# A change to a kernel

A Trainium2 kernel in Tile for eight cores. Each change is traced through the code before it is run; then its result is given, and at the end why.

## The inputs

From the reference program:

~~~python
kernel_name = 'mk_adaln_d1_jaxref_r8_5d3679'
~~~

The reference program's inputs, by name, type and shape, before any split over the cores:

~~~text
L0_attn_x: bfloat16 [4, 1024, 256]
L0_attn_ln1_w: bfloat16 [256]
L0_attn_in_proj_w: bfloat16 [4256, 256]
L0_attn_conv_w: bfloat16 [2176, 1, 4]
L0_attn_conv_b: bfloat16 [2176]
L0_attn_A_log: bfloat16 [32]
L0_attn_D_param: bfloat16 [32]
L0_attn_dt_bias: bfloat16 [32]
L0_attn_mnorm_w: bfloat16 [2048]
L0_attn_out_proj_w: bfloat16 [256, 2048]
L0_attn_ln2_w: bfloat16 [256]
L0_attn_mlp_in_w: bfloat16 [2048, 256]
L0_attn_mlp_out_w: bfloat16 [256, 1024]
L0_ffn_weight: bfloat16 [256, 256]
L0_ffn_rram_variation: bfloat16 [256, 256]
L0_c: bfloat16 [4, 256]
L0_wmod: bfloat16 [256, 1536]
~~~

## The kernel

This version passes the check below. Parts that the changes do not touch are left out, as marked.

~~~python
import functools
from concourse import mybir
import concourse.bass as bass
from concourse.libnrt import (
    PhysicalAddress,
    get_dma_mask_from_physical,
    logical_to_physical_core_id,
    TRN2_NUM_CORES_PER_NODE,
)
from concourse.kernels.custom_comms.operand import DstId, remote_transfer
BF = mybir.dt.bfloat16
F32 = mybir.dt.float32
F16 = mybir.dt.float16
ALU = mybir.AluOpType
AF = mybir.ActivationFunctionType
AX = mybir.AxisListType
def input_shard_spec():
    ab = ("core_a", "core_b")
    return {
        "L0_attn_x": (ab, None, None),
        "L0_c": (ab, None),
        "L0_attn_A_log": ("hbm",),
        "L0_attn_D_param": ("hbm",),
        "L0_attn_dt_bias": ("hbm",),
        "L0_attn_mnorm_w": ("hbm",),
        "L0_attn_out_proj_w": (None, "hbm"),
    }
@functools.cache
def _phys(slot):
    return [
        logical_to_physical_core_id(lg, slot, trn_type="TRN2")
        for lg in range(TRN2_NUM_CORES_PER_NODE)
    ]
def _route(arm, rank_to):
    ph = _phys(arm.node_id_4 & 1)
    lg = ph.index(arm.pa.phys)
    dst = ph[lg - lg % 8 + rank_to]
    pa = PhysicalAddress.from_phys(dst)
    return DstId(rid=pa.rid, pnc=pa.pnc), get_dma_mask_from_physical(arm.pa.phys, dst)
def _mask_to(arm, rank_from, rank_to):
    ph = _phys(arm.node_id_4 & 1)
    lg = ph.index(arm.pa.phys)
    base = lg - lg % 8
    return get_dma_mask_from_physical(ph[base + rank_from], ph[base + rank_to])
def _rank(arm):
    ph = _phys(arm.node_id_4 & 1)
    return ph.index(arm.pa.phys) % 8
def kernel(tc, ins, outs):
    nc = tc.nc
    V, S, G, T = nc.vector, nc.scalar, nc.gpsimd, nc.tensor
# ... lines 51 to 54 left out
    ENG = mybir.EngineType
    es = ExitStack()
    with es:
        es.enter_context(tc.manual_schedule(engines={ENG.PE, ENG.Activation, ENG.DVE, ENG.Pool, ENG.SP}))
        P = es.enter_context(tc.sbuf_pool(name="const", bufs=1))
        W1 = es.enter_context(tc.sbuf_pool(name="w1", bufs=1))
        W2 = es.enter_context(tc.sbuf_pool(name="w2", bufs=2))
        W3 = es.enter_context(tc.sbuf_pool(name="w3", bufs=3))
        W4 = es.enter_context(tc.sbuf_pool(name="w4", bufs=3))
        XSP = es.enter_context(tc.sbuf_pool(name="xs", bufs=1))
        PG = es.enter_context(tc.psum_pool(name="pg", bufs=2))
        PX = es.enter_context(tc.psum_pool(name="px", bufs=3))
        PY = es.enter_context(tc.psum_pool(name="py", bufs=2))
        PD = es.enter_context(tc.psum_pool(name="pd", bufs=1))
        def pg(name="pg", dt=F32, n=512):
            return PG.tile([128, n], dt, name=name, tag="pg")
        BLK = [(0, 512), (512, 256), (768, 256)]
        NB = len(BLK)
        x = i_["x"]
        xT = XSP.tile([128, 2, 1024], BF, name="xT", tag="XS2")
        ipw = i_["in_proj_w"]
        wx = P.tile([128, 2, 1024], BF, name="wx")
        wz = P.tile([128, 2, 1024], BF, name="wz")
        wbc = P.tile([128, 2, 128], BF, name="wbc")
        wdt = P.tile([128, 2, 16], BF, name="wdt")
        wmod = XSP.tile([128, 2, 1536], BF, name="wmod", tag="XS3")
        wmv = i_["wmod"][:, :].rearrange("(k p) n -> p k n", p=128)
        hv = P.tile([16, 2], BF, name="hv")
        cw = P.tile([128, 9, 4], BF, name="cw")
        cb = P.tile([128, 9], BF, name="cb")
        cwd, cbd = i_["conv_w"], i_["conv_b"]
        wo = P.tile([128, 8, 256], BF, name="wo")
        wmi = P.tile([128, 2, 2048], BF, name="wmi")
        wmo = P.tile([128, 8, 256], BF, name="wmo")
        wf = W1.tile([128, 2, 256], BF, name="wf")
        wr = W1.tile([128, 2, 256], BF, name="wr")
        xown = [P.tile([128, 2, n // 2], BF, name="xown%d" % i) for i, (_, n) in enumerate(BLK)]
        hown = [P.tile([128, 2, n // 2], BF, name="hown%d" % i) for i, (_, n) in enumerate(BLK)]
        def vecload(name, src, cols, eng):
            t = P.tile([128, cols], BF, name=name)
            eng.dma_start(out=t[:], in_=src.rearrange("(k p) -> p k", p=128))
            return t
# ... lines 97 to 103 left out
        nc.scalar.dma_start(out=cw[:, 8, :], in_=cwd[2048:2176, :, :].rearrange("p o t -> p (o t)"))
        nc.scalar.dma_start(out=cb[:, 8:9], in_=cbd[2048:2176].unsqueeze(1))
        nc.sync.dma_start_transpose(out=wx[:], in_=ipw[bass.ds(q * 1024 + 2048, 1024), :])
        nc.sync.dma_start(out=hv[:, 0:1], in_=i_["A_log"][:].unsqueeze(1))
        nc.sync.dma_start(out=hv[:, 1:2], in_=i_["dt_bias"][:].unsqueeze(1))
        nc.sync.dma_start(
            out=cw[:, 0:8, :],
# ... lines 111 to 119 left out
        onesm = P.tile([128, 128], BF, name="onesm")
        V.memset(onesm[:], 1.0 / 256.0)
        epsc = P.tile([128, 2], F32, name="epsc")
        V.memset(epsc[:, 0:1], 1e-5)
        V.memset(epsc[:, 1:2], 1e-19)
        ident = P.tile([128, 128], BF, name="ident")
# ... lines 126 to 130 left out
        ones1 = P.tile([128, 128], BF, name="ones1")
        V.memset(ones1[:], 1.0)
        caus = P.tile([128, 64], F32, name="caus")
# ... lines 134 to 139 left out
        rmask = P.tile([128, 8, 64], BF, name="rmask")
        G.memset(rmask[:], 1.0)
        G.memset(rmask[:, :, 0:1], 0.0)
        KL8 = P.tile([128, 8, 192], F16, name="KL8")
        MV8 = P.tile([128, 8, 16, 64], F16, name="MV8")
        KL = [KL8[:, 4 * g : 4 * g + 4, :] for g in range(2)]
        MV = [MV8[:, 4 * g : 4 * g + 4, :, :] for g in range(2)]
        mk = P.tile([128, 64], F16, name="mk")
        mt = P.tile([128, 64], F16, name="mt")
        G.memset(mk[96:128, :], -20000.0)
        G.affine_select(out=mk[96:128, :], in_=mk[96:128, :], pattern=[[1, 64]], compare_op=ALU.is_ge,
                        fill=0.0, base=-2, channel_multiplier=-2)
        G.memset(mt[96:128, :], 1.0)
        G.affine_select(out=mt[96:128, :], in_=mt[96:128, :], pattern=[[1, 64]], compare_op=ALU.is_ge,
                        fill=0.0, base=0, channel_multiplier=-2)
        G.affine_select(out=mt[96:128, :], in_=mt[96:128, :], pattern=[[-1, 64]], compare_op=ALU.is_ge,
                        fill=0.0, base=1, channel_multiplier=2)
# ... lines 157 to 161 left out
        mhi = P.tile([128, 1], F32, name="mhi")
        mlo = P.tile([128, 1], F32, name="mlo")
        selr = P.tile([128, 16], F16, name="selr")
        idv = ident[:].rearrange("p (g e h) -> p g e h", e=2, h=16)
        V.tensor_reduce(out=mhi[:], in_=idv[:, :, 0, :], axis=AX.XY, op=ALU.add)
        V.tensor_reduce(out=mlo[:], in_=idv[:, :, 1, :], axis=AX.XY, op=ALU.add)
# ... lines 168 to 179 left out
        xn = P.tile([128, 2, 1024], BF, name="xn")
        xTs = P.tile([128, 2, 4, 8, 2, 64], BF, name="xTs")
        BT = P.tile([128, 1024], BF, name="BT")
        GC = P.tile([128, 2, 1024], BF, name="GC")
        sz = P.tile([128, 8, 1024], BF, name="sz")
        mod = P.tile([128, 12], F32, name="mod")
        ca1 = P.tile([128, 2], F32, name="ca1")
        sc = P.tile([128, 2], BF, name="sc")
        cf = P.tile([128, 2], F32, name="cf")
        def modcols(j0, j1):
            mp = pg("mp")
            for j in range(j0, j1):
                for kt in range(2):
                    T.matmul(
                        mp[:, j : j + 1], lhsT=wmod[:, kt, 128 * j : 128 * j + 128],
                        rhs=sc[:, kt : kt + 1], start=(kt == 0), stop=(kt == 1),
                    )
            V.tensor_copy(out=mod[:, j0:j1], in_=mp[:, j0:j1])
        def f32vec(name, src, cols):
            t = P.tile([128, cols], F32, name=name)
            V.tensor_copy(out=t[:], in_=src)
            return t
        def rsqrt(out, src, scale):
            lv = W1.tile([128, src.shape[-1]], F32, name="lv", tag="lv")
            S.activation(out=lv[:], in_=src, func=AF.Ln, bias=epsc[:, 0:1], scale=scale)
            S.activation(out=out, in_=lv[:], func=AF.Exp, scale=-0.5)
        nrm = [{}, {}]
        def n1(b):
            d = nrm[b]
            tk = slice(512 * b, 512 * b + 512)
            mean = pg("mean")
            for kt in range(2):
                T.matmul(mean[:], lhsT=onesm[:], rhs=xT[:, kt, tk], start=(kt == 0), stop=(kt == 1))
            d["xc"] = xc = W2.tile([128, 2, 512], BF, name="xc", tag="dty")
            d["sq"] = sq = W1.tile([128, 2, 512], BF, name="sq", tag="s%d" % b)
            for kt in range(2):
                V.tensor_tensor(out=xc[:, kt, :], in0=xT[:, kt, tk], in1=mean[:], op=ALU.subtract)
                S.activation(out=sq[:, kt, :], in_=xc[:, kt, :], func=AF.Square)
        def n2(b):
            d = nrm[b]
            xc, sq = d["xc"], d["sq"]
            var = pg("var")
            for kt in range(2):
                T.matmul(var[:], lhsT=onesm[:], rhs=sq[:, kt, :], start=(kt == 0), stop=(kt == 1))
            rs = W2.tile([128, 512], BF, name="rs")
            rsqrt(rs[:], var[:], 1.0)
            V.tensor_tensor(out=xc[:], in0=xc[:], in1=rs[:].unsqueeze(1).to_broadcast([128, 2, 512]), op=ALU.mult)
        def n3(b):
            d = nrm[b]
            xc = d["xc"]
            d["sq2"] = sq2 = W1.tile([128, 2, 512], BF, name="sq2", tag="s%d" % (2 + b))
            d["hT"] = hT = W1.tile([128, 2, 512], BF, name="hT", tag="s%d" % (4 + b))
            for kt in range(2):
                V.tensor_scalar(
                    out=hT[:, kt, :], in0=xc[:, kt, :], scalar1=ca1[:, kt : kt + 1],
                    scalar2=mod[:, kt : kt + 1], op0=ALU.mult, op1=ALU.add,
                )
                S.activation(out=sq2[:, kt, :], in_=hT[:, kt, :], func=AF.Square)
        def n4(b):
# ... lines 239 to 244 left out
            rs2 = W2.tile([128, 512], BF, name="rs2", tag="rs")
# ... lines 246 to 252 left out
        V.tensor_scalar(out=cf[:], in0=c_sb[:], scalar1=-1.0, scalar2=80.0, op0=ALU.mult, op1=ALU.min)
        S.activation(out=cf[:], in_=cf[:], func=AF.Exp)
        n1(0)
        n1(1)
        V.tensor_scalar(out=cf[:], in0=cf[:], scalar1=1.0, scalar2=None, op0=ALU.add)
        V.reciprocal(out=cf[:], in_=cf[:])
        V.tensor_tensor(out=sc[:], in0=cf[:], in1=c_sb[:], op=ALU.mult)
        modcols(0, 4)
        V.tensor_scalar(out=ca1[:], in0=mod[:, 2:4], scalar1=1.0, scalar2=None, op0=ALU.add)
# ... lines 262 to 264 left out
        for w in (wbc, wdt):
            for kt in range(2):
                V.tensor_scalar(out=w[:, kt, :], in0=w[:, kt, :], scalar1=ln1f[:, kt : kt + 1], scalar2=None, op0=ALU.mult)
        wdt8 = P.tile([128, 2, 8, 16], BF, name="wdt8")
        V.tensor_copy(out=wdt8[:], in_=wdt[:].unsqueeze(2).to_broadcast([128, 2, 8, 16]))
        wB2 = P.tile([128, 2, 2, 64], BF, name="wB2")
        wC2 = P.tile([128, 2, 2, 64], BF, name="wC2")
        V.tensor_copy(out=wB2[:], in_=wbc[:, :, 0:64].unsqueeze(2).to_broadcast([128, 2, 2, 64]))
        V.tensor_copy(out=wC2[:], in_=wbc[:, :, 64:128].unsqueeze(2).to_broadcast([128, 2, 2, 64]))
        halo = P.tile([128, 10, 3], BF, name="halo")
        dW = P.tile([128, 10, 4, 128], BF, name="dW", tag="big")
        dup = P.tile([128, 2, 2, 64], BF, name="dup")
        sel16 = P.tile([16, 8, 16], BF, name="sel16")
        cvec = P.tile([128, 5], BF, name="cvec")
        bcf = P.tile([128, 12], F32, name="bcf")
        Alog, dtb = bcf[:, 10:11], bcf[:, 11:12]
        V.tensor_copy(out=dup[:, 0, :, :], in_=ident[:, 0:64].unsqueeze(1).to_broadcast([128, 2, 64]))
        V.tensor_copy(out=dup[:, 1, :, :], in_=ident[:, 64:128].unsqueeze(1).to_broadcast([128, 2, 64]))
        V.tensor_copy(out=sel16[:], in_=ident[0:16, 0:16].unsqueeze(1).to_broadcast([16, 8, 16]))
        V.tensor_copy(out=cvec[:, 0:4], in_=cw[:, 8, :])
        V.tensor_copy(out=cvec[:, 4:5], in_=cb[:, 8:9])
        vp = pg("vp")
        for i in range(2):
            T.matmul(vp[:, 5 * i : 5 * i + 5], lhsT=dup[:, i, :, :].rearrange("p a b -> p (a b)"), rhs=cvec[:], start=True, stop=True)
        T.matmul(vp[:, 10:12], lhsT=sel16[:].rearrange("p a b -> p (a b)"), rhs=hv[:], start=True, stop=True)
        V.tensor_copy(out=bcf[:], in_=vp[:, 0:12])
        cwf = f32vec("cwf", cw[:].rearrange("p a b -> p (a b)"), 36)
        cbf = f32vec("cbf", cb[:, 0:8], 8)
        def conv_w(k, t):
            return bcf[:, 5 * (k - 8) + t : 5 * (k - 8) + t + 1] if k >= 8 else cwf[:, 4 * k + t : 4 * k + t + 1]
        def conv_b(k):
            return bcf[:, 5 * (k - 8) + 4 : 5 * (k - 8) + 5] if k >= 8 else cbf[:, k : k + 1]
        def diag(k, eng=None):
            for t in range(4):
                (eng or V).tensor_scalar(out=dW[:, k, t, :], in0=ident[:], scalar1=conv_w(k, t), scalar2=None, op0=ALU.mult)
        diag(8)
        n4(0)
# ... lines 302 to 305 left out
        Dv = P.tile([128, 8], BF, name="Dv")
        for e in range(2):
            nc.sync.dma_start(
                out=Dv[64 * e : 64 * e + 64, :],
                in_=i_["D_param"][:].rearrange("(k e) -> e k", e=2)[e : e + 1, :].to_broadcast([64, 8]),
            )
        nc.sync.dma_start(out=wmod[:, :, 512:1536], in_=wmv[:, :, 512:1536])
# ... lines 313 to 319 left out
        negA = P.tile([128, 1], F32, name="negA")
        cvn = [0]
        def cvt():
            cvn[0] += 1
            k = cvn[0] % 6
            if k < 3:
                return PX.tile([128, 512], F32, name="cv", tag="dps")
            if k < 5:
                return PY.tile([128, 512], F32, name="cv", tag="yp")
            return PD.tile([128, 512], F32, name="cv", tag="sp")
        def proj(lhs, tk, name):
            p = pg(name)
            for kt in range(2):
                T.matmul(p[:], lhsT=lhs(kt), rhs=xn[:, kt, tk], start=(kt == 0), stop=(kt == 1))
            return p
        def pre(k, b):
            tk = slice(512 * b, 512 * b + 512)
            if k < 8:
                p = proj(lambda kt: wx[:, kt, 128 * k : 128 * k + 128], tk, "pX")
            else:
                w = wB2 if k == 8 else wC2
                p = proj(lambda kt: w[:, kt, :, :].rearrange("p a b -> p (a b)"), tk, "pB")
            U = W4.tile([128, 515], BF, name="U", tag="U")
            if b == 0:
                V.memset(U[:, 0:3], 0.0)
            else:
                V.tensor_copy(out=U[:, 0:3], in_=halo[:, k, :])
            V.tensor_copy(out=U[:, 3:515], in_=p[:])
# ... lines 348 to 350 left out
        def conv(k, b, U):
            p = cvt()
            for t in range(4):
                T.matmul(p[:], lhsT=dW[:, k, t, :], rhs=U[:, t : t + 512], start=(t == 0), stop=(t == 3))
            tk = slice(512 * b, 512 * b + 512)
            if k < 8:
                S.activation(
                    out=xTs[:, b, k % 4, :, k // 4, :], in_=p[:].rearrange("p (c s) -> p c s", s=64),
                    func=AF.Silu, bias=conv_b(k),
                )
            elif k == 8:
                S.activation(out=BT[:, tk], in_=p[:], func=AF.Silu, bias=conv_b(8))
            else:
                S.activation(out=GC[64:128, 0, tk], in_=p[64:128, :], func=AF.Silu, bias=conv_b(9)[64:128, :])
                S.activation(out=GC[0:64, 1, tk], in_=p[0:64, :], func=AF.Silu, bias=conv_b(9)[0:64, :])
        def zpart(b, k):
            tk = slice(512 * b, 512 * b + 512)
            p = proj(lambda kt: wz[:, kt, 128 * k : 128 * k + 128], tk, "pZ")
            S.activation(out=sz[:, k, tk], in_=p[:], func=AF.Silu)
        XS = [None, None]
        def xtrans(b):
            XS[b] = [
                XSP.tile([128, 4, 8, 128], BF, name="XS%d" % (2 * b + a), tag="XS%d" % (2 * b + a)) for a in range(2)
            ]
            for a in range(2):
                nc.sync.dma_start_transpose(
                    out=XS[b][a][:].rearrange("p k c f -> p (k c) f"),
                    in_=xTs[:, b, :, :, :, :].rearrange("p k c a s -> p (k c a s)"),
                )
        dts = [{}, {}]
        def dt1(b):
            d = dts[b]
            tk = slice(512 * b, 512 * b + 512)
            dp = pg("dp")
            for kt in range(2):
                T.matmul(dp[:], lhsT=wdt8[:, kt, :, :].rearrange("p a b -> p (a b)"), rhs=xn[:, kt, tk], start=(kt == 0), stop=(kt == 1))
            d["y"] = y = W2.tile([128, 512], F32, name="dty", tag="dty")
            ay = W1.tile([128, 512], F32, name="day", tag="s%d" % b)
            S.activation(out=y[:], in_=dp[:], func=AF.Relu, bias=dtb)
            S.activation(out=ay[:], in_=dp[:], func=AF.Abs, bias=dtb)
            S.activation(out=ay[:], in_=ay[:], func=AF.Exp, scale=-1.0)
            S.activation(out=ay[:], in_=ay[:], func=AF.Ln, bias=1.0)
            G.tensor_tensor(out=y[:], in0=y[:], in1=ay[:], op=ALU.add)
            d["da"] = da = W1.tile([128, 512], F32, name="dda", tag="s%d" % (4 + b))
            G.tensor_scalar(out=da[:], in0=y[:], scalar1=negA[:], scalar2=-80.0, op0=ALU.mult, op1=ALU.max)
        def dt2(b):
            d = dts[b]
            y = d["y"]
            S.activation(out=y[32:64, :], in_=y[32:64, :], func=AF.Ln, bias=epsc[32:64, 1:2])
        def dt3(b):
            d = dts[b]
            y, da = d["y"], d["da"]
            cum = W1.tile([128, 512], F32, name="cum", tag="s%d" % (2 + b))
            V.tensor_tensor_scan(cum[:], rmask[:].rearrange("p a b -> p (a b)"), da[:], 0.0, op0=ALU.mult, op1=ALU.add)
            G.tensor_scalar(out=y[0:32, :], in0=cum[0:32, :], scalar1=-1.0, scalar2=None, op0=ALU.mult)
            G.tensor_copy(out=y[64:96, :], in_=cum[64:96, :])
            hi = W2.tile([128, 512], F16, name="hi", tag="aX")
            G.tensor_copy(out=hi[0:96, :], in_=y[0:96, :])
            G.tensor_tensor(out=y[0:96, :], in0=y[0:96, :], in1=hi[0:96, :], op=ALU.subtract)
            G.tensor_scalar(out=y[0:96, :], in0=y[0:96, :], scalar1=mlo[0:96, :], scalar2=None, op0=ALU.mult)
            vt = P.tile([128, 512], F16, name="val%d" % b)
            d["v"] = vt
            d["hi"] = hi
        def dt4(b):
            d = dts[b]
            vt, hi, y = d["v"], d["hi"], d["y"]
            V.scalar_tensor_tensor(out=vt[0:96, :], in0=hi[0:96, :], scalar=mhi[0:96, :], in1=y[0:96, :], op0=ALU.mult, op1=ALU.add)
        def fill(g, n=1):
            vt = dts[g // 2]["v"]
            g2 = 4 * (g % 2)
            sl = slice(64 * g2, 64 * g2 + 256 * n)
            G.tensor_copy(out=KL8[0:64, g2 : g2 + 4 * n, 64:128], in_=vt[0:64, sl].rearrange("p (c s) -> p c s", s=64))
            for h in range(16):
                nc.sync.dma_start(
                    out=MV8[64 + h : 96 : 16, g2 : g2 + 4 * n, h, :],
                    in_=vt[64 + h : 96 : 16, sl].rearrange("p (c s) -> p c s", s=64),
                )
        Btok = P.tile([128, 16, 64], BF, name="Btok")
        def gpart(b):
            gps = pg("gps")
            bps = PG.tile([128, 8, 64], BF, name="bps", tag="pg")
            for c8 in range(8):
                c = 8 * b + c8
                ck = slice(64 * c, 64 * c + 64)
                for hf in range(2):
                    T.matmul(
                        gps[64 * hf : 64 * hf + 64, 64 * c8 : 64 * c8 + 64], lhsT=BT[0:64, ck], rhs=GC[0:64, 1, ck],
                        start=True, stop=True, skip_group_check=True,
                    )
            for c8 in range(8):
# ... lines 441 to 446 left out
            for hf in range(2):
                rows = slice(64 * hf, 64 * hf + 64)
                V.tensor_tensor(
                    out=GC[rows, hf, tk].rearrange("p (c s) -> p c s", s=64),
                    in0=gps[rows, :].rearrange("p (c s) -> p c s", s=64),
                    in1=caus[rows, :].unsqueeze(1).to_broadcast([64, 8, 64]), op=ALU.mult,
                )
        Dvf = P.tile([128, 8], F32, name="Dvf")
        dD = P.tile([128, 8, 128], BF, name="dD")
        ln2f = P.tile([128, 2], F32, name="ln2f")
        mnf = P.tile([128, 8], F32, name="mnf")
        cb1 = P.tile([128, 2], F32, name="cb1")
        ga = P.tile([128, 2], F32, name="ga")
        gt = P.tile([128, 2], F32, name="gt")
        scb = P.tile([128, 2, 128], BF, name="scb")
        gbr = P.tile([128, 256], F32, name="gbr")
        wfin = P.tile([128, 2, 256], BF, name="wfin")
        def guard(out, src, tmp):
            V.tensor_scalar(out=tmp, in0=src, scalar1=0.0, scalar2=2.0, op0=ALU.is_ge, op1=ALU.mult)
            V.scalar_tensor_tensor(out=out, in0=src, scalar=-1.0, in1=src, op0=ALU.mult, op1=ALU.max)
            V.tensor_scalar(out=out, in0=out, scalar1=0.25, scalar2=None, op0=ALU.max)
            V.scalar_tensor_tensor(out=out, in0=tmp, scalar=-1.0, in1=out, op0=ALU.add, op1=ALU.mult)
        def late(i):
            if i == 0:
# ... lines 471 to 473 left out
                for k in range(4):
                    V.tensor_scalar(out=dD[:, k, :], in0=ident[:], scalar1=Dvf[:, k : k + 1], scalar2=None, op0=ALU.mult)
            elif i == 1:
                for k in range(4, 8):
                    V.tensor_scalar(out=dD[:, k, :], in0=ident[:], scalar1=Dvf[:, k : k + 1], scalar2=None, op0=ALU.mult)
            elif i == 3:
                modcols(4, 12)
                V.tensor_scalar(out=cb1[:], in0=mod[:, 8:10], scalar1=1.0, scalar2=None, op0=ALU.add)
                guard(ga[:], mod[:, 4:6], gt[:])
                V.tensor_copy(out=scb[:], in_=sc[:].unsqueeze(2).to_broadcast([128, 2, 128]))
            elif i == 4:
# ... lines 485 to 487 left out
                gbt = W1.tile([128, 256], F32, name="gbt", tag="s0")
                gbs = W1.tile([128, 256], F32, name="gbs", tag="s1")
# ... lines 490 to 497 left out
            elif i == 7:
                V.tensor_scalar(out=wmi[:, 0, :], in0=wmi[:, 0, :], scalar1=ln2f[:, 0:1], scalar2=None, op0=ALU.mult)
            elif i == 8:
                V.tensor_scalar(out=wmi[:, 1, :], in0=wmi[:, 1, :], scalar1=ln2f[:, 1:2], scalar2=None, op0=ALU.mult)
        def late_ffn():
            wq = W1.tile([128, 2, 256], F32, name="wq", tag="s4")
            wq2 = W1.tile([128, 2, 256], F32, name="wq2", tag="s5")
            G.tensor_scalar(out=wq[:], in0=wf[:], scalar1=0.2, scalar2=0.6, op0=ALU.is_gt, op1=ALU.mult)
            G.tensor_scalar(out=wq2[:], in0=wf[:], scalar1=-0.2, scalar2=-0.6, op0=ALU.is_lt, op1=ALU.mult)
            G.tensor_tensor(out=wq[:], in0=wq[:], in1=wq2[:], op=ALU.add)
            G.tensor_tensor(out=wq[:], in0=wq[:], in1=wr[:], op=ALU.add)
            return wq
        S.activation(out=negA[:], in_=Alog, func=AF.Exp)
        G.tensor_scalar(out=negA[:], in0=negA[:], scalar1=-1.0, scalar2=None, op0=ALU.mult)
        dt1(0)
        dt1(1)
# ... lines 514 to 516 left out
        order = [8, 9, 0, 4, 1, 5, 2, 6, 3, 7]
        prev = None
        for kt in range(2):
            V.tensor_scalar(out=wx[:, kt, :], in0=wx[:, kt, :], scalar1=ln1f[:, kt : kt + 1], scalar2=None, op0=ALU.mult)
        for i, k in enumerate(order):
            cur = (k, 0, pre(k, 0))
# ... lines 523 to 536 left out
        for kt in range(2):
            V.tensor_scalar(out=wz[:, kt, :], in0=wz[:, kt, :], scalar1=ln1f[:, kt : kt + 1], scalar2=None, op0=ALU.mult)
        prev = None
        for i, k in enumerate(order):
            cur = (k, 1, pre(k, 1))
# ... lines 542 to 553 left out
        V.scalar_tensor_tensor(
            out=wfin[:], in0=wq[:], scalar=-0.5, in1=gbr[:].unsqueeze(1).to_broadcast([128, 2, 256]),
            op0=ALU.mult, op1=ALU.mult,
        )
        gpart(1)
        for k in range(8):
            zpart(1, k)
        hFs = [P.tile([128, 512], F32, name="hF%d" % i) for i in range(2)]
        hG = P.tile([128, 512], F32, name="hG")
        front = {}
        def f_decay(c):
            kl, mv = KL[c // 4 % 2], MV[c // 4 % 2]
            E = W1.tile([128, 2, 512], BF, name="E", tag="s%d" % (c % 3))
            aS = W3.tile([128, 8], F32, name="aS", tag="aS")
            dN = W3.tile([128, 8], F32, name="dN", tag="dN")
            for a in range(2):
                dps = PX.tile([128, 512], F32, name="dps", tag="dps")
                lh = kl[:, c % 4, 64:192] if a == 0 else kl[:, c % 4, 0:128]
                T.matmul(
                    dps[:], lhsT=lh, rhs=mv[:, c % 4, 8 * a : 8 * a + 8, :].rearrange("p a b -> p (a b)"),
                    start=True, stop=True,
                )
                S.activation(out=E[:, a, :], in_=dps[:], func=AF.Exp)
                d63 = dps[:].rearrange("p (j t) -> p j t", t=64)
                so = 64 * a
                S.activation(out=aS[so : so + 64, :], in_=d63[so : so + 64, :, 63], func=AF.Exp)
                so = 64 - so
                S.activation(out=dN[so : so + 64, :], in_=d63[so : so + 64, :, 63], func=AF.Exp)
            front[c] = {"E": E, "aS": aS, "dN": dN}
        def f_mask(c):
            d = front[c]
            ck = slice(64 * c, 64 * c + 64)
            d["M"] = M = W1.tile([128, 2, 8, 64], BF, name="M", tag="s%d" % (3 + c % 2))
            V.tensor_tensor(
                out=M[:], in0=d["E"][:].rearrange("p a (j t) -> p a j t", t=64),
                in1=GC[:, :, ck].unsqueeze(2).to_broadcast([128, 2, 8, 64]), op=ALU.mult,
            )
        def f_scale(c):
            d = front[c]
            if c < 15:
                b, c8 = divmod(c, 8)
                d["aX"] = aX = W2.tile([128, 8, 64], BF, name="aX", tag="aX")
                G.tensor_tensor(
                    out=aX[:].rearrange("p (k e) f -> p k e f", e=2),
                    in0=XS[b][0][:, :, c8, :].rearrange("p k (e f) -> p k e f", e=2),
                    in1=d["aS"][:].rearrange("p (k e) -> p k e", e=2).unsqueeze(3).to_broadcast([128, 4, 2, 64]), op=ALU.mult,
                )
        def chunk_back(c):
            b, c8 = divmod(c, 8)
            d = front.pop(c)
            M, dN = d["M"], d["dN"]
            ck = slice(64 * c, 64 * c + 64)
            if c < 15:
                aX = d["aX"]
                sp = PD.tile([128, 512], F32, name="sp", tag="sp")
                T.matmul(sp[64:128, :], lhsT=Btok[0:64, c, :], rhs=aX[0:64, :, :].rearrange("p a b -> p (a b)"), start=True, stop=True)
                T.matmul(sp[0:64, :], lhsT=Btok[64:128, c, :], rhs=aX[64:128, :, :].rearrange("p a b -> p (a b)"), start=True, stop=True)
                hF = hFs[c % 2]
                if c > 0:
                    G.tensor_tensor(
                        out=hG[:].rearrange("p (j f) -> p j f", f=64), in0=hFs[1 - c % 2][:].rearrange("p (j f) -> p j f", f=64),
                        in1=dN[:].unsqueeze(2).to_broadcast([128, 8, 64]), op=ALU.mult,
                    )
                f_scale(c + 1)
                if c > 0:
                    V.tensor_tensor(out=hF[:], in0=hG[:], in1=sp[:], op=ALU.add)
                else:
                    V.tensor_copy(out=hF[:], in_=sp[:])
                nb, n8 = divmod(c + 1, 8)
                hv4 = hF[:].rearrange("p (k f) -> p k f", f=128)
                V.tensor_copy(out=XS[nb][0][64:128, :, n8, :], in_=hv4[64:128])
                S.activation(out=XS[nb][1][0:64, :, n8, :], in_=hv4[0:64], func=AF.Copy)
            yp = PY.tile([128, 8, 64], F32, name="yp", tag="yp")
            for k in range(8):
                T.matmul(yp[:, k, :], lhsT=dD[:, k, :], rhs=xTs[:, b, k % 4, c8, k // 4, :], start=(k == 0), stop=False, skip_group_check=True)
            for k in range(8):
                a, jj = divmod(k, 4)
                for e in range(2):
                    j = 2 * jj + e
                    T.matmul(
                        yp[64 * e : 64 * e + 64, k, :], lhsT=XS[b][a][:, jj, c8, 64 * e : 64 * e + 64], rhs=M[:, a, j, :],
                        start=False, stop=True, skip_group_check=True,
                    )
            d["yp"] = yp
            return yp
        gd = P.tile([64, 1024], BF, name="gd")
        def chunk_out(c, yp):
            b, c8 = divmod(c, 8)
            ck = slice(64 * c, 64 * c + 64)
            V.tensor_tensor(out=sz[:, :, ck], in0=yp[:], in1=sz[:, :, ck], op=ALU.mult)
        def chunk_sq(c):
            ck = slice(64 * c, 64 * c + 64)
            p = pg("gram")
            for k in range(8):
                T.matmul(p[0:64, 0:64], lhsT=sz[:, k, ck], rhs=sz[:, k, ck], start=(k == 0), stop=(k == 7))
            V.tensor_tensor(out=gd[:, ck], in0=p[0:64, 0:64], in1=ident[0:64, 0:64], op=ALU.mult)
        st = [P.tile([128, 2, 3, n // 2], BF, name="st%d" % i) for i, (_, n) in enumerate(BLK)]
        rv = [P.tile([128, 3, n // 2], BF, name="rv%d" % i) for i, (_, n) in enumerate(BLK)]
        own = [P.tile([128, 3, n // 2], BF, name="own%d" % i) for i, (_, n) in enumerate(BLK)]
        fin = [P.tile([128, n // 256, 256], BF, name="fin%d" % i) for i, (_, n) in enumerate(BLK)]
        gat = [nc.dram_tensor("gat%d" % i, [8, n // 256, 128, 256], BF) for i, (_, n) in enumerate(BLK)]
        def out_o(i, o):
            t0, n = BLK[i]
            p = pg("po")
            for k in range(8):
                T.matmul(p[:, 0:n], lhsT=wo[:, k, 128 * o : 128 * o + 128], rhs=sz[:, k, t0 : t0 + n], start=(k == 0), stop=(k == 7))
            S.activation(out=st[i][:, :, o, :], in_=p[:, 0:n].rearrange("p (u t) -> p u t", u=2), func=AF.Copy)
        def out_ss(i):
            t0, n = BLK[i]
            p = pg("pss")
            T.matmul(p[:, 0:n], lhsT=ones1[0:64, :], rhs=gd[:, t0 : t0 + n], start=True, stop=True)
            V.tensor_copy(out=st[i][:, :, 2, :], in_=p[:, 0:n].rearrange("p (u t) -> p u t", u=2))
        def exchange(i):
            sem = coll.sems[i]
            for arm in tc.SwitchCoreId([ENG.Pool], n=512):
                r = _rank(arm)
                dst, mask = _route(arm, r ^ 1)
                coll.remote_dma_fused(
                    [remote_transfer(dst_ids=[dst], dma_engine_mask=mask, remote_sem=sem.sem,
                                     src=st[i][:, 1 - r % 2, :, :], dst=rv[i][:])]
                )
                coll.wait_inc(sem, bin(_mask_to(arm, r ^ 1, r)).count("1"), acquire=[rv[i][:]])
            nc.sync.dma_start(out=own[i][:], in_=st[i][:, bass.ds(q, 1), :, :].squeeze(1))
        def mm2(p, lhs, rhs, n):
            for kt in range(n):
                T.matmul(p, lhsT=lhs(kt), rhs=rhs(kt), start=(kt == 0), stop=(kt == n - 1))
        def alloc(i):
            flat = XSP.tile([128, 4096], BF, name="pb%d" % i, tag="XS%d" % (1 - i % 2))
            known = {}
            pos = [0]
            def get(name, dt, *shape):
                if i % 2 == 0 and name in ("hg", "ao", "lt", "rsm"):
                    return W1.tile([128, *shape], dt, name=name, tag=name)
                if name not in known:
                    n = 1
                    for k in shape:
                        n *= k
                    n *= 2 if dt == F32 else 1
                    known[name] = flat[:, pos[0] : pos[0] + n]
                    pos[0] += n
                    assert pos[0] <= 4096
                v = known[name]
                v = v.bitcast(F32) if dt == F32 else v
                return v.rearrange("p (a b) -> p a b", a=shape[0]) if len(shape) == 2 else v
            return get
        def post(i):
            m = BLK[i][1] // 2
            al = alloc(i)
            LNE = "natural_log_exp_and_others"
            tot = al("tot", BF, 3, m)
            V.tensor_tensor(out=tot[:], in0=own[i][:], in1=rv[i][:], op=ALU.add)
            rsm = al("rsm", BF, m)
            rsqrt(rsm[:], tot[:, 2, :], 1.0 / 2048.0)
            yield
            xr = al("xr", BF, 2, m)
            V.tensor_tensor(out=xr[:], in0=tot[:, 0:2, :], in1=rsm[:].unsqueeze(1).to_broadcast([128, 2, m]), op=ALU.mult)
            V.tensor_tensor(out=xr[:], in0=xr[:], in1=hown[i][:], op=ALU.add)
            sq = al("sqp", BF, 2, m)
            S.activation(out=sq[:], in_=xr[:], func=AF.Square)
            yield
            p = pg("pv")
            mm2(p[:, 0:m], lambda k: onesm[:], lambda k: sq[:, k, :], 2)
            rsx = al("rsm", BF, m)
            rsqrt(rsx[:], p[:, 0:m], 1.0)
            yield
            xn2 = al("xn2", BF, 2, m)
            V.tensor_tensor(out=xn2[:], in0=xr[:], in1=rsx[:].unsqueeze(1).to_broadcast([128, 2, m]), op=ALU.mult)
            yield
            hg = al("hg", BF, 8, m)
            S.preload_act_table_set("silu_and_others")
            w = 512 // m
            for k0 in range(0, 8, w):
                p1 = pg("pgate")
                p2 = PX.tile([128, 512], F32, name="pup", tag="dps")
# ... lines 728 to 733 left out
                sg = W2.tile([128, 512], BF, name="sg", tag="sg")
# ... lines 735 to 744 left out
            for o in range(2):
                V.scalar_tensor_tensor(
                    out=x1[:, o, :], in0=ao[:, o, :], scalar=ga[:, o : o + 1], in1=xown[i][:, o, :],
                    op0=ALU.mult, op1=ALU.add,
                )
            yield
            p = pg("pmean")
            mm2(p[:, 0:m], lambda k: onesm[:], lambda k: x1[:, k, :], 2)
            xc = al("xc2", BF, 2, m)
            V.tensor_tensor(out=xc[:], in0=x1[:], in1=p[:, 0:m].unsqueeze(1).to_broadcast([128, 2, m]), op=ALU.subtract)
            sq = al("sqp", BF, 2, m)
            S.activation(out=sq[:], in_=xc[:], func=AF.Square)
            yield
            p = pg("pvar")
            mm2(p[:, 0:m], lambda k: onesm[:], lambda k: sq[:, k, :], 2)
            rsl = al("rsm", BF, m)
            rsqrt(rsl[:], p[:, 0:m], 1.0)
            yield
            V.tensor_tensor(out=xc[:], in0=xc[:], in1=rsl[:].unsqueeze(1).to_broadcast([128, 2, m]), op=ALU.mult)
            h2 = al("h2", BF, 2, m)
            for kt in range(2):
                V.tensor_scalar(
                    out=h2[:, kt, :], in0=xc[:, kt, :], scalar1=cb1[:, kt : kt + 1],
                    scalar2=mod[:, 6 + kt : 7 + kt], op0=ALU.mult, op1=ALU.add,
                )
            lt = al("lt", BF, 2, m)
            V.tensor_scalar(out=lt[:], in0=h2[:], scalar1=-0.33, scalar2=None, op0=ALU.is_lt)
            V.tensor_scalar(out=h2[:], in0=h2[:], scalar1=0.33, scalar2=None, op0=ALU.is_gt)
            V.tensor_tensor(out=lt[:], in0=lt[:], in1=h2[:], op=ALU.subtract)
            yield
            p = pg("pf")
            nt = m // 128
            for tt in range(nt):
                o = p[:, 256 * tt : 256 * tt + 256]
                for kt in range(2):
                    T.matmul(o[:, 128 * kt : 128 * kt + 128], lhsT=x1[:, kt, 128 * tt : 128 * tt + 128], rhs=ident[:], start=(tt == 0 and kt == 0), stop=False, skip_group_check=True)
                for kt in range(2):
                    T.matmul(o, lhsT=lt[:, kt, 128 * tt : 128 * tt + 128], rhs=wfin[:, kt, :], start=False, stop=(kt == 1), skip_group_check=True)
            V.tensor_copy(out=fin[i][:], in_=p[:, 0 : 256 * nt].rearrange("p (a b) -> p a b", a=nt))
        def gather(i):
            t0, n = BLK[i]
            nt = n // 256
            sem = coll.sems[NB + i]
            od = outs[0]
            for arm in tc.SwitchCoreId([ENG.Pool, ENG.SP], n=512):
                r = _rank(arm)
                if r:
                    dst, mask = _route(arm, 0)
                    for tt in range(nt):
                        coll.remote_dma_fused(
                            [remote_transfer(dst_ids=[dst], dma_engine_mask=mask, remote_sem=sem.sem,
                                             src=fin[i][:, tt, :], dst=gat[i][r, tt, :, :])]
                        )
                    continue
                cnt = nt * sum(bin(_mask_to(arm, k, 0)).count("1") for k in range(1, 8))
                coll.wait_inc(sem, cnt, acquire=[gat[i][:, :, :, :]])
                nc.sync.dma_start(
                    out=od[0, t0 : t0 + n // 2, :].rearrange("(t p) d -> p t d", p=128), in_=fin[i][:]
                )
                nc.sync.dma_start(
                    out=od[0, t0 + n // 2 : t0 + n, :], in_=gat[i][1, :, :, :].rearrange("t p d -> (t p) d")
                )
                nc.sync.dma_start(
                    out=od[1:4, t0 : t0 + n, :],
                    in_=gat[i][2:8, :, :, :].rearrange("(b u) t p d -> b (u t p) d", u=2),
                )
        S.preload_act_table_set("natural_log_exp_and_others")
        f_decay(0)
        f_mask(0)
        f_scale(0)
        for a, rows in ((0, slice(64, 128)), (1, slice(0, 64))):
            V.memset(XS[0][a][rows, :, 0, :], 0.0)
        f_decay(1)
        coll = es.enter_context(
            tc.collective(
                replica_groups=[list(range(8))],
# ... lines 821 to 823 left out
        gens = {}
        def step(i):
            if i not in gens:
                gens[i] = post(i)
            next(gens[i], None)
        def mid(c):
            if c >= 10:
                step(0)
            if c >= 14:
                step(1)
        def after(c):
            if c == 3:
                fill(2)
            elif c == 7:
                fill(3)
                out_o(0, 0)
            elif c == 8:
                out_ss(0)
                out_o(0, 1)
            elif c == 9:
                exchange(0)
            elif c == 11:
                out_o(1, 0)
            elif c == 12:
                out_ss(1)
                out_o(1, 1)
                step(0)
            elif c == 13:
                exchange(1)
            elif c == 15:
                chunk_sq(15)
                step(1)
            if c >= 10 and c != 12:
                step(0)
        for c in range(16):
            if c + 2 < 16:
                f_decay(c + 2)
            yp = chunk_back(c)
            mid(c)
# ... lines 863 to 866 left out
            chunk_out(c, yp)
            after(c)
        out_ss(2)
        out_o(2, 0)
        out_o(2, 1)
        exchange(2)
        gather(0)
        for _ in range(7):
            step(1)
        gather(1)
        for _ in range(10):
            step(2)
        gather(2)
~~~

## The check

Each version is built for the chip and then run in the instruction-level simulator with its race detector on. The run must end, and the outputs must be finite and agree with the reference within bounds. A version can fail by a data race, a semaphore race, a deadlock, NaN or inf, wrong values, a read of memory that it has not written, or a refusal by the build. The simulator fills memory that was never written with NaN and refuses most reads of bytes that still belong to an earlier tile. Tile gives a tile its slot at its first write; tiles of one tag take their slots in the order in which the code first writes them, while other ready work may be reordered; a deadlock over slots is found when the kernel is built.

## Change 1, to the kernel above

~~~diff
--- before.py
+++ after.py
@@ -59,8 +59,7 @@
         P = es.enter_context(tc.sbuf_pool(name="const", bufs=1))
         W1 = es.enter_context(tc.sbuf_pool(name="w1", bufs=1))
         W2 = es.enter_context(tc.sbuf_pool(name="w2", bufs=2))
-        W3 = es.enter_context(tc.sbuf_pool(name="w3", bufs=3))
-        W4 = es.enter_context(tc.sbuf_pool(name="w4", bufs=3))
+        W4 = es.enter_context(tc.sbuf_pool(name="w4", bufs=5))
         XSP = es.enter_context(tc.sbuf_pool(name="xs", bufs=1))
         PG = es.enter_context(tc.psum_pool(name="pg", bufs=2))
         PX = es.enter_context(tc.psum_pool(name="px", bufs=3))
@@ -328,7 +327,7 @@
                 return PY.tile([128, 512], F32, name="cv", tag="yp")
             return PD.tile([128, 512], F32, name="cv", tag="sp")
         def proj(lhs, tk, name):
-            p = pg(name)
+            p = cvt() if name == "pZ" else pg(name)
             for kt in range(2):
                 T.matmul(p[:], lhsT=lhs(kt), rhs=xn[:, kt, tk], start=(kt == 0), stop=(kt == 1))
             return p
@@ -404,17 +403,18 @@
             V.tensor_tensor_scan(cum[:], rmask[:].rearrange("p a b -> p (a b)"), da[:], 0.0, op0=ALU.mult, op1=ALU.add)
             G.tensor_scalar(out=y[0:32, :], in0=cum[0:32, :], scalar1=-1.0, scalar2=None, op0=ALU.mult)
             G.tensor_copy(out=y[64:96, :], in_=cum[64:96, :])
-            hi = W2.tile([128, 512], F16, name="hi", tag="aX")
-            G.tensor_copy(out=hi[0:96, :], in_=y[0:96, :])
-            G.tensor_tensor(out=y[0:96, :], in0=y[0:96, :], in1=hi[0:96, :], op=ALU.subtract)
+            hi = W4.tile([128, 515], F16, name="hi", tag="U")
+            G.tensor_copy(out=hi[0:96, 0:512], in_=y[0:96, :])
+            G.tensor_tensor(out=y[0:96, :], in0=y[0:96, :], in1=hi[0:96, 0:512], op=ALU.subtract)
             G.tensor_scalar(out=y[0:96, :], in0=y[0:96, :], scalar1=mlo[0:96, :], scalar2=None, op0=ALU.mult)
             vt = P.tile([128, 512], F16, name="val%d" % b)
             d["v"] = vt
             d["hi"] = hi
+            del hi
         def dt4(b):
             d = dts[b]
             vt, hi, y = d["v"], d["hi"], d["y"]
-            V.scalar_tensor_tensor(out=vt[0:96, :], in0=hi[0:96, :], scalar=mhi[0:96, :], in1=y[0:96, :], op0=ALU.mult, op1=ALU.add)
+            V.scalar_tensor_tensor(out=vt[0:96, :], in0=hi[0:96, 0:512], scalar=mhi[0:96, :], in1=y[0:96, :], op0=ALU.mult, op1=ALU.add)
         def fill(g, n=1):
             vt = dts[g // 2]["v"]
             g2 = 4 * (g % 2)
@@ -561,11 +561,11 @@
         hFs = [P.tile([128, 512], F32, name="hF%d" % i) for i in range(2)]
         hG = P.tile([128, 512], F32, name="hG")
         front = {}
+        AHEAD = 3
+        HGV = (10, 11, 14, 15)
         def f_decay(c):
             kl, mv = KL[c // 4 % 2], MV[c // 4 % 2]
             E = W1.tile([128, 2, 512], BF, name="E", tag="s%d" % (c % 3))
-            aS = W3.tile([128, 8], F32, name="aS", tag="aS")
-            dN = W3.tile([128, 8], F32, name="dN", tag="dN")
             for a in range(2):
                 dps = PX.tile([128, 512], F32, name="dps", tag="dps")
                 lh = kl[:, c % 4, 64:192] if a == 0 else kl[:, c % 4, 0:128]
@@ -574,12 +574,20 @@
                     start=True, stop=True,
                 )
                 S.activation(out=E[:, a, :], in_=dps[:], func=AF.Exp)
-                d63 = dps[:].rearrange("p (j t) -> p j t", t=64)
-                so = 64 * a
-                S.activation(out=aS[so : so + 64, :], in_=d63[so : so + 64, :, 63], func=AF.Exp)
-                so = 64 - so
-                S.activation(out=dN[so : so + 64, :], in_=d63[so : so + 64, :, 63], func=AF.Exp)
-            front[c] = {"E": E, "aS": aS, "dN": dN}
+            front[c] = {"E": E}
+        aSs = P.tile([128, 16, 8], F32, name="aSs")
+        dNs = P.tile([128, 16, 8], F32, name="dNs")
+        aXs = {}
+        def f_small(g, n=1):
+            p = PX.tile([128, 2, 4 * n, 8], F32, name="small", tag="dps")
+            for a in range(2):
+                for c in range(4 * n):
+                    cc = 4 * (g % 2) + c
+                    lh = KL8[:, cc, 64:192] if a == 0 else KL8[:, cc, 0:128]
+                    T.matmul(p[:, a, c, :], lhsT=lh, rhs=MV8[:, cc, 8 * a : 8 * a + 8, 63], start=True, stop=True)
+            for a in range(2):
+                for t, so in ((aSs, 64 * a), (dNs, 64 - 64 * a)):
+                    S.activation(out=t[so : so + 64, 4 * g : 4 * g + 4 * n, :], in_=p[so : so + 64, a, :, :], func=AF.Exp)
         def f_mask(c):
             d = front[c]
             ck = slice(64 * c, 64 * c + 64)
@@ -589,39 +597,40 @@
                 in1=GC[:, :, ck].unsqueeze(2).to_broadcast([128, 2, 8, 64]), op=ALU.mult,
             )
         def f_scale(c):
-            d = front[c]
             if c < 15:
                 b, c8 = divmod(c, 8)
-                d["aX"] = aX = W2.tile([128, 8, 64], BF, name="aX", tag="aX")
+                aXs[c] = W4.tile([128, 515], BF, name="aX", tag="U")
+                aX = aXs[c][:, 0:512].rearrange("p (a b) -> p a b", b=64)
                 G.tensor_tensor(
-                    out=aX[:].rearrange("p (k e) f -> p k e f", e=2),
+                    out=aX.rearrange("p (k e) f -> p k e f", e=2),
                     in0=XS[b][0][:, :, c8, :].rearrange("p k (e f) -> p k e f", e=2),
-                    in1=d["aS"][:].rearrange("p (k e) -> p k e", e=2).unsqueeze(3).to_broadcast([128, 4, 2, 64]), op=ALU.mult,
+                    in1=aSs[:, c, :].rearrange("p (k e) -> p k e", e=2).unsqueeze(3).to_broadcast([128, 4, 2, 64]), op=ALU.mult,
                 )
         def chunk_back(c):
             b, c8 = divmod(c, 8)
             d = front.pop(c)
-            M, dN = d["M"], d["dN"]
+            M, dN = d["M"], dNs[:, c, :]
             ck = slice(64 * c, 64 * c + 64)
             if c < 15:
-                aX = d["aX"]
+                aXt = aXs.pop(c)
+                aX = aXt[:, 0:512].rearrange("p (a b) -> p a b", b=64)
                 sp = PD.tile([128, 512], F32, name="sp", tag="sp")
                 T.matmul(sp[64:128, :], lhsT=Btok[0:64, c, :], rhs=aX[0:64, :, :].rearrange("p a b -> p (a b)"), start=True, stop=True)
                 T.matmul(sp[0:64, :], lhsT=Btok[64:128, c, :], rhs=aX[64:128, :, :].rearrange("p a b -> p (a b)"), start=True, stop=True)
                 hF = hFs[c % 2]
                 if c > 0:
-                    G.tensor_tensor(
+                    (V if c in HGV else G).tensor_tensor(
                         out=hG[:].rearrange("p (j f) -> p j f", f=64), in0=hFs[1 - c % 2][:].rearrange("p (j f) -> p j f", f=64),
-                        in1=dN[:].unsqueeze(2).to_broadcast([128, 8, 64]), op=ALU.mult,
+                        in1=dN.unsqueeze(2).to_broadcast([128, 8, 64]), op=ALU.mult,
                     )
-                f_scale(c + 1)
+                f_scale(c + AHEAD)
                 if c > 0:
                     V.tensor_tensor(out=hF[:], in0=hG[:], in1=sp[:], op=ALU.add)
                 else:
                     V.tensor_copy(out=hF[:], in_=sp[:])
                 nb, n8 = divmod(c + 1, 8)
                 hv4 = hF[:].rearrange("p (k f) -> p k f", f=128)
-                V.tensor_copy(out=XS[nb][0][64:128, :, n8, :], in_=hv4[64:128])
+                S.activation(out=XS[nb][0][64:128, :, n8, :], in_=hv4[64:128], func=AF.Copy)
                 S.activation(out=XS[nb][1][0:64, :, n8, :], in_=hv4[0:64], func=AF.Copy)
             yp = PY.tile([128, 8, 64], F32, name="yp", tag="yp")
             for k in range(8):
@@ -652,12 +661,16 @@
         own = [P.tile([128, 3, n // 2], BF, name="own%d" % i) for i, (_, n) in enumerate(BLK)]
         fin = [P.tile([128, n // 256, 256], BF, name="fin%d" % i) for i, (_, n) in enumerate(BLK)]
         gat = [nc.dram_tensor("gat%d" % i, [8, n // 256, 128, 256], BF) for i, (_, n) in enumerate(BLK)]
-        def out_o(i, o):
+        pos = {}
+        def out_o(i, o, h=None):
             t0, n = BLK[i]
-            p = pg("po")
-            for k in range(8):
+            if h != 1:
+                pos[i, o] = pg("po")
+            p = pos[i, o]
+            for k in range(8) if h is None else range(4 * h, 4 * h + 4):
                 T.matmul(p[:, 0:n], lhsT=wo[:, k, 128 * o : 128 * o + 128], rhs=sz[:, k, t0 : t0 + n], start=(k == 0), stop=(k == 7))
-            S.activation(out=st[i][:, :, o, :], in_=p[:, 0:n].rearrange("p (u t) -> p u t", u=2), func=AF.Copy)
+            if h != 0:
+                S.activation(out=st[i][:, :, o, :], in_=p[:, 0:n].rearrange("p (u t) -> p u t", u=2), func=AF.Copy)
         def out_ss(i):
             t0, n = BLK[i]
             p = pg("pss")
@@ -809,9 +822,11 @@
                     in_=gat[i][2:8, :, :, :].rearrange("(b u) t p d -> b (u t p) d", u=2),
                 )
         S.preload_act_table_set("natural_log_exp_and_others")
+        f_small(0, 2)
         f_decay(0)
         f_mask(0)
-        f_scale(0)
+        for c in range(AHEAD):
+            f_scale(c)
         for a, rows in ((0, slice(64, 128)), (1, slice(0, 64))):
             V.memset(XS[0][a][rows, :, 0, :], 0.0)
         f_decay(1)
@@ -827,33 +842,32 @@
                 gens[i] = post(i)
             next(gens[i], None)
         def mid(c):
-            if c >= 10:
+            if c >= 11:
                 step(0)
-            if c >= 14:
-                step(1)
         def after(c):
-            if c == 3:
+            if c == 1:
                 fill(2)
-            elif c == 7:
+            elif c == 4:
+                f_small(2)
+            elif c == 5:
                 fill(3)
-                out_o(0, 0)
             elif c == 8:
+                f_small(3)
+                out_o(0, 0, 0)
+            elif c == 9:
+                out_o(0, 0, 1)
                 out_ss(0)
                 out_o(0, 1)
-            elif c == 9:
                 exchange(0)
-            elif c == 11:
+            elif c == 12:
                 out_o(1, 0)
-            elif c == 12:
+            elif c == 13:
                 out_ss(1)
                 out_o(1, 1)
-                step(0)
-            elif c == 13:
                 exchange(1)
             elif c == 15:
                 chunk_sq(15)
-                step(1)
-            if c >= 10 and c != 12:
+            if c >= 11 and c not in (12, 13):
                 step(0)
         for c in range(16):
             if c + 2 < 16:
@@ -870,10 +884,12 @@
         out_o(2, 0)
         out_o(2, 1)
         exchange(2)
+        for _ in range(12):
+            step(0)
         gather(0)
-        for _ in range(7):
+        for _ in range(12):
             step(1)
         gather(1)
-        for _ in range(10):
+        for _ in range(12):
             step(2)
         gather(2)
~~~

### Trace

1. Hunks in order.
   - Pools: `W3` goes; `W4` (tag "U") 3 to 5 slots.
   - `proj`: "pZ" tiles come from `cvt()` (PX/PY/PD) instead of PG.
   - `dt3`/`dt4`: `hi` moves from W2 "aX" to W4 "U", 515 wide, used 0:512.
   - `f_decay`: loses `aS`, `dN`; new `f_small` fills `aSs`, `dNs` [128,16,8] through a PX "dps" tile.
   - `f_scale`: aX moves to "U", three chunks ahead.
   - `chunk_back`: hG on V for c in 10, 11, 14; the XS[nb][0] state write moves from V to S.
   - `out_o`: can be split in halves, with a `pos` dict.
   - Start-up, `mid`, `after` and tail: calls to fill, f_small, out_* and step move.

2. Space. "U" grows by two tiles of 1030 B (about 2.1 KB). W2 "aX" had two 1024 B slots and loses its last user. `aSs` and `dNs` add 512 B each; the six aS/dN tiles go. Net growth is about 1 KB per partition. The total cannot be formed from the printed lines. PSUM stays at 2+3+2+1 = 8 banks; the `small` tile is at most 2·8·8·4 = 512 B.

3. pZ through `cvt()`. Does a zpart tile block a conv tile? In `zpart` T writes and S reads at once; conv does the same with the same two engines. The reader is never queued behind a later allocation of the same tag, so PD's single slot turns over. After `zpart(1,k)` the next "dps" user is `f_small(0, 2)`, which only waits for S Silu reads queued earlier.

4. `hi` in "U". Shape and dtype: F16 515 equals BF 515 in bytes. `G.tensor_copy(out=hi[0:96, 0:512])` writes what `in0=hi[0:96, 0:512]` reads; rows 96:128 and columns 512:515 are never read. `del hi` drops only the local name; `d["hi"]` was set on the line before. Could a U of `pre` wait for a slot that `hi` holds until a later `dt4` on V? That depends on how many U tiles are live at once between the dt3 and dt4 calls, which are in left-out lines. The visible need is prev and cur (two U), plus at most two `hi`: four of five slots. Nothing printed shows a cycle.

5. `f_small` against the old exps. Old: for a=0, aS rows 0:64 and dN rows 64:128 from column 63 of each j. New: rhs `MV8[:, cc, 8 * a : 8 * a + 8, 63]` computes just that column; `(aSs, 64 * a), (dNs, 64 - 64 * a)` gives the same row halves. Shapes: p[so:so+64, a] is [64, 4n, 8], as is the output 4g:4g+4n. Every matmul has start=True and accumulates nothing, so clearing the bank's bits, as the Trainium skill describes for `first_mm` (PSUM page), loses no data. K is 128 on both operands, both F16. S reads PSUM and writes SBUF, which is legal.

6. Who fills KL8/MV8 before each f_small?
   - g=0, n=2 reads cc 0..7. Groups 0 and 1 must be filled before the loop, since `after` never fills group 1 and f_decay(4) runs at c=2.
   - `fill(2)` at after(1) overwrites cc 0..3. The last group 0 reader is f_decay(3), issued at the top of c=1. Closed, and f_small(0,2) came earlier still.
   - `fill(3)` at after(5) overwrites cc 4..7. The last reader, f_decay(7), is issued at the top of c=5.
   - f_small(2) at after(4) reads cc 0..3 after fill(2); f_decay(8) at c=6 likewise.
   - f_small(3) at after(8) reads cc 4..7 after fill(3).

   fill(2) needs `dts[1]["v"]`; no dt4 call stands in the loop, so it is earlier.

7. Readers of `aSs` and `dNs`. f_scale(0..2) follows f_small(0,2). In chunk_back(4) f_scale(7) reads column 7, covered. In chunk_back(5) f_scale(8) reads column 8, written at after(4). In chunk_back(9) f_scale(12) reads column 12, written at after(8). dNs: c=8 and c=12 come after those writes. Nothing is read unwritten.

8. State write against the early f_scale. XS[b][0][64:128] of chunk c+1 holds tokens until chunk_back(c) overwrites it, so f_scale(c+1) must be traced first. Now f_scale(c+1) is traced in chunk_back(c-2); f_scale(0..2) precedes the memset of slot 0. Reading further ahead is the safe direction. Does f_scale(8), at c=5, read XS[1] too soon? Its transposes are traced before the loop, and Tile orders the DMA with G. The move from V to S keeps partitions 64:128 on both sides; Tile adds S's waits for hF, and T's later read waits for S.

9. aX slots: chunk_back(c) reads aX(c) on T, then f_scale(c+3) allocates. Live are c..c+3, at most four of five. aX(c) is released by T matmuls which need only an earlier G op. `aXs.pop(14)` is the last pop, and f_scale(15) and later do nothing.

10. hG on V: both inputs are SBUF fp32 starting at partition 0, so no quadrant difference. At c=10, hG on V reads hFs[1] from V's add at c=9, earlier work. At c=12 G rewrites hG after V's reads, an order Tile tracks.

11. Split out_o(0,0). At after(8) po takes a pg slot with k 0..3; at after(9) k 4..7 finishes it. Between them the printed lines show no pg request; a chunk_sq in the left-out lines would take one. With two slots, one gram at a time fits, as V frees it without needing po. The other pg bank is separate, so a gram `start` does not clear po's bits. `pos` in `alloc` is local there, so the names do not collide.

12. Readiness: out_o(0,*) needs chunks 0..7, done by c=7. out_o(1,0) at c=12 needs 8..11, done. out_ss(1) at c=13 needs gd through 11; a chunk_sq one iteration late, as `chunk_sq(15)` at the end suggests, satisfies it. exchange(0) at after(9) precedes step(0) at mid(11), and exchange(1) at 13 precedes the first step(1), now in the tail.

13. Step counts. Old post(2) got 10 steps, so ten suffice. New post(0): mid 11..15 gives 5, after 11, 14, 15 gives 3, the tail 12. post(1) and post(2) get 12 each. `next(gens[i], None)` absorbs the extras. fin[0] is complete before gather(0). post(0) takes XS1 first at c=11, after chunk 7; post(2) takes it after post(0) ends.

14. Weighing. Every printed new read has an earlier writer, and overwritten slots have earlier readers. The riskiest access is f_small(2) reading refilled KL8/MV8, closed by `if c == 1: fill(2)` standing after f_decay(3) and before c=4. The remaining exposure is `hi` in the U rotation and the unseen space total. The forecast is a pass.

Verdict before the run: it passes the check (chance of passing: 80 in 100).

### Result

The version passed the check.

## Why change 1 passed

A near version read memory that it had not written, or went out of bounds:

~~~text
concourse.bass_interp.WorkerFailure: Worker process crashed during simulation: 1 (exit code 1), 2 (exit code 1), 3 (exit code 1), 4 (exit code 1), 5 (exit code 1), 6 (exit code 1), 7 (exit code 1), 8 (exit code 1)
Worker 1 raised RuntimeError: Attempt to read data for sbuf tensor aSs_942 (id: 136) accessed memory that's uninitialized
(The other workers' errors are in this exception's `raised`, and on stderr.)
~~~

From that version to this one:

~~~diff
--- before.py
+++ after.py
@@ -562,5 +562,5 @@
         hG = P.tile([128, 512], F32, name="hG")
         front = {}
-        AHEAD = 4
+        AHEAD = 3
         HGV = (10, 11, 14, 15)
         def f_decay(c):
~~~

Moving the decay factors into `aSs` has them written in batches, apart from `f_decay`. `f_small(0, 2)` writes columns 0 to 7 before the loop, `f_small(2)` writes 8 to 11 in `after(4)`, and `f_small(3)` writes 12 to 15 in `after(8)`. The reader is `f_scale(c + AHEAD)` inside `chunk_back(c)`, which the loop issues before `after(c)`.

`AHEAD = 3` keeps it right: `chunk_back(4)` reads column 7, and column 8 is first read in `chunk_back(5)`, after `after(4)`. Column 12 is read in `chunk_back(9)`, after `after(8)`.

The near version differs only in `AHEAD = 4`. There `chunk_back(4)` calls `f_scale(8)`, which reads `aSs[:, 8, :]` before `f_small(2)` in `after(4)`. Its message says "sbuf tensor aSs_942 ... accessed memory that's uninitialized". It names the tensor but not the column; column 8 is likely, since reads of 0 to 7 are covered and the other early read, of column 12 in `chunk_back(8)` before `after(8)`, comes later. The start-up reads, columns 0 to 3, are covered too.

The rule comes from the code order and the message: a read traced ahead of its only writer has nothing to wait for.

On a chip. No chip run of this version is shown, and a pass in the simulator leaves that open.

The trace in hindsight. The forecast was right. Two give too little ground. Step 9 says that the T matmuls need only an earlier G op; they also wait for the single `sp` slot, which V's add or copy of the chunk before frees, and that too rests on work issued earlier. Step 13 takes its ten steps from post(2); post(0) had 12 steps in the version that passed, and now gets up to 20. Step 7 decided it: it traced `f_scale(7)` in `chunk_back(4)`, `f_scale(8)` in `chunk_back(5)` and `f_scale(12)` in `chunk_back(9)` against `after(4)` and `after(8)`, the very margin that the near version loses. Step 14 named a neighbouring access, `f_small(2)` reading the refilled KL8/MV8, as riskiest, although `aSs` columns 8 and 12 are read in the trip right after the one that writes them. Step 4 (U slots around dt3 and dt4), step 6 (the first fills), step 8 (transposes before the loop), step 11 (a gram between the halves) and step 12 (chunk_sq one iteration late) rested in part on left-out lines. The pass settles, for the checker, those doubts and the space total.

To carry over. When a change lengthens a lookahead over a table filled in batches, find the first trip that reads each batch's first column and check that its writer is issued earlier, counting the order of calls within the trip.
